# A change to a kernel

A Trainium2 kernel in raw Bass. Each change is traced through the code before it is run; then its result is given, and at the end why.

## The inputs

The reference program's inputs, by name, type and shape:

~~~text
x: float32 [4, 512, 128]
ctx_1024: float32 [4, 77, 128]
L0_xattn_Wq: float32 [128, 128]
L0_xattn_bq: float32 [128]
L0_xattn_Wk: float32 [128, 128]
L0_xattn_bk: float32 [128]
L0_xattn_Wv: float32 [128, 128]
L0_xattn_bv: float32 [128]
L0_xattn_Wo: float32 [128, 128]
L0_xattn_bo: float32 [128]
L0_ffn_w_router: float32 [8, 128]
L0_ffn_Wg: float32 [8, 256, 128]
L0_ffn_Wu: float32 [8, 256, 128]
L0_ffn_Wd: float32 [8, 128, 256]
L0_ffn_sg: float32 [256, 128]
L0_ffn_su: float32 [256, 128]
L0_ffn_sd: float32 [128, 256]
L1_attn_W_qkv: float32 [384, 128]
L1_xattn_ln_media_w: float32 [128]
L1_xattn_ln_media_b: float32 [128]
L1_xattn_ln_lat_w: float32 [128]
L1_xattn_ln_lat_b: float32 [128]
L1_xattn_Wq: float32 [128, 1024]
L1_xattn_bq: float32 [1024]
L1_xattn_Wkv: float32 [128, 2048]
L1_xattn_bkv: float32 [2048]
L1_xattn_Wout: float32 [1024, 128]
L1_xattn_bout: float32 [128]
L1_ffn_cn_w1: float32 [128, 128]
L1_ffn_cn_b1: float32 [128]
L1_ffn_cn_w2: float32 [128, 64]
L1_ffn_cn_b2: float32 [64]
L1_ffn_cn_w3: float32 [64, 32]
L1_ffn_cn_b3: float32 [32]
L1_ffn_cn_w4: float32 [32, 1]
L1_ffn_cn_b4: float32 [1]
L1_ffn_gc_w1: float32 [128, 64]
L1_ffn_gc_b1: float32 [64]
L1_ffn_gc_w2: float32 [64, 32]
L1_ffn_gc_b2: float32 [32]
L1_ffn_gc_w3: float32 [32, 1]
L1_ffn_gc_b3: float32 [1]
L1_ffn_adaptive_range: float32 [1]
~~~

## The kernel

This version passes the check below. Parts that the changes do not touch are left out, as marked.

~~~python
from contextlib import ExitStack
import concourse.bass as bass
from concourse import mybir
F32 = mybir.dt.float32
F32R = mybir.dt.float32r
U32 = mybir.dt.uint32
ACT = mybir.ActivationFunctionType
ALU = mybir.AluOpType
AX = mybir.AxisListType
P = 128
B, S, D = 4, 512, 128
NT = S // P
TILES = B * NT
CK = 77
NH = 16
DH = D // NH
DW = 64
INNER = NH * DW
NHP = NH // 2
HALF = NHP // 2
PAIRS = B * NHP
KEYS = S + CK
KEYS_PAD = KEYS + 1
KB = (KEYS + P - 1) // P
E, HID = 8, 256
EXPERTS = E + 1
HB = HID // P
CYCLES = 3
CHUNKS = (NH * CK + P - 1) // P
HG = 4
HPG = NH // HG
LN_EPS = 1e-5
COS_EPS = 1e-8
L2_EPS = 1e-12
KSUM_EPS = 1e-6
LN_SCALE = 65536.0
SCALE_N = DH ** -0.5
SCALE_W = DW ** -0.5
D_NORMS = [(kind, b) for b in range(4) for kind in ("D", "lat")]
LN_KEYS = ([("A", b) for b in range(B)] + [("media", 0)] + [("B", b) for b in range(B)]
           + [("C", b) for b in range(B)] + D_NORMS
           + [("E", b) for b in range(B)] + [("F", b) for b in range(B)])
LN = {key: n for n, key in enumerate(LN_KEYS)}
def chunk_rows(c):
    return min(P, NH * CK - P * c)
def chunk_heads(c):
    first = P * c // CK
    return first, (P * c + chunk_rows(c) - 1) // CK - first + 1
def value_pieces():
    pieces = []
    for h in range(NH):
        at = CK * h
        while at < CK * (h + 1):
            c = at // P
            end = min(CK * (h + 1), P * (c + 1))
            pieces += [(h, c, at - CK * h, at - P * c, end - at)]
            at = end
    return pieces
# ... lines 59 to 76 left out
LAST_ROUTER = 3
BIAS_ROW = 5
D_INPUT, D_QKV, D_SUMS, D_NORMED = 1, 2, 3, 11
LAST_INPUT = (0, 0, B - 1)
def coupling_groups(c):
    return [range(B)] if c < CYCLES - 1 else [range(2), range(2, B)]
def early_batch(e_all, after):
    b, rest = divmod(e_all - after - EXPERTS + 1, EXPERTS)
    return b if rest == 0 and 0 <= b < B - 1 else None
# ... lines 86 to 129 left out
LA, LV = lane_a_tasks(), lane_v_tasks()
SLOTS = 2 * KB
STEPS = PAIRS
HEAD_SLOTS = {2: 1, 7: 0}
MAX_UNITS = {0: [0], 1: [1, 2], 2: [3, 4], 3: [5, 6], 4: [7], 5: [8, 9]}
OD_STEPS = {(0, 8): (1, 0), (0, 9): (1, 1), (2, 9): (2, 0), (3, 9): (2, 1), (5, 9): (3, 0), (6, 9): (3, 1)}
LAT_STEPS = {1: 1, 4: 2, 7: 3}
NORM_STEPS = {(p, slot): (i, b) for p, b in LAT_STEPS.items() for i, slot in enumerate((1, 3, 4, 6))}
# ... lines 138 to 143 left out
    b, hp = divmod(p, NHP)
# ... lines 145 to 157 left out
def splits(tasks, slot):
    now = [(key, 0) for key in tasks.get(slot, []) if key[0] in ("Q", "K", "Kt")]
    return ([(key, 1) for key in tasks.get(slot - 1, []) if key[0] in ("Q", "K")] + now
            + [(key, 1) for key, _ in now if key[0] == "Kt"])
PROLOGUE = ([("Q", 0), ("K", 0), ("Kt", 0), ("soft",), ("V", 0, 0), ("max", 0), ("max", 1), ("V", 0, 2), ("max", 2), ("max", 3),
             ("V", 0, 4), ("max", 4), ("max", 5), ("V", 0, 6), ("max", 6), ("max", 7), ("V", 0, 8), ("max", 8), ("max", 9),
             ("qT", 2), ("c", 0), ("kv", 2), ("Q", 1), ("qT", 3), ("K", 1), ("kv", 3), ("Kt", 1)])
EPILOGUE = [("yE", B - 1)]
def proj_tasks():
    t = [key for key in PROLOGUE if key[0] not in ("max", "soft", "qT")]
    for p in range(STEPS):
        for slot in range(SLOTS):
            t += step_tasks(p).get(slot, [])
    return {key: n for n, key in enumerate(t + EPILOGUE)}
PJ = proj_tasks()
def decoder(nc, x, ctx, wq0, bq0, wk0, bk0, wv0, bv0, wo0, bo0, w_router, w_g, w_u, w_d, s_g, s_u, s_d, w_qkv,
# ... lines 174 to 176 left out
    with es:
        def sb(name, shape, dt=F32):
            return es.enter_context(nc.sbuf_tensor(name, shape, dt))
        def sem(name):
            return es.enter_context(nc.semaphore(name))
        X_EVEN = sb("X_EVEN", [P, TILES, D])
        x_odd_at = nc.sbuf_base
        X_ODD = sb("X_ODD", [P, TILES, D])
        XS = {"0": X_EVEN, "A": X_ODD, "B": X_EVEN, "C": X_ODD, "D": X_EVEN, "E": X_ODD}
        xt_at = nc.sbuf_base
        XT = sb("XT", [P, B, S])
        Y = sb("Y", [P, B, NT, D])
        big_at = nc.sbuf_base
        BIG = sb("BIG", [P, 6656])
        reg_at = nc.sbuf_base
        REG = sb("REG", [P, 6400])
# ... lines 193 to 195 left out
        MEDT = sb("MEDT", [P, B, KEYS_PAD - S])
# ... lines 197 to 248 left out
        KVB = sb("KVB", [P, B, D + NH])
        qa_at = (nc.sbuf_base + 31) // 32 * 32
        QA = [[sb(f"QA{r}{h}", [P, S], F32R) for h in range(2)] for r in range(3)]
        KA = [[sb(f"KA{r}{h}", [P, KEYS_PAD], F32R) for h in range(2)] for r in range(3)]
        QB = [[sb(f"QB{r}{h}", [P, S], F32R) for h in range(2)] for r in range(3)]
# ... lines 254 to 259 left out
        VXA = sb("VXA", [P, 2 * KB * NH * (DW + 1)])
        VX = VXA[:, 0:KB * NHP * 3 * DW].rearrange("p (j c n d) -> p j c n d", j=KB, c=NHP, n=3)
        NW = HB * EXPERTS * D
# ... lines 263 to 265 left out
        def over(name, at, shape):
            return nc.alloc_sbuf_tensor_at(name, shape, F32R, offset=at)
        UPHI = over("UPHI", reg_at, [P, 2, EXPERTS * HB, P])
        UPLO = over("UPLO", vxa_at, [P, 2, EXPERTS * HB, P])
        XHI = over("XHI", reg_at + 4 * (6400 - 2 * S), [P, 2, S])
        XLO = over("XLO", xt_at, [P, B, S])
        WQHI, WQLO = over("WQHI", big_at + 4 * 5184, [P, INNER]), over("WQLO", wq1_at, [P, INNER])
        MEDHI, MEDLO = over("MEDHI", big_at + 4 * 6208, [P, B, KEYS_PAD - S]), over("MEDLO", medt_at, [P, B, KEYS_PAD - S])
        WKVHI, WKVLO = over("WKVHI", big_at + 4 * 3072, [P, 2 * INNER]), over("WKVLO", reg_at + 4 * (6400 - 2 * INNER), [P, 2 * INNER])
        LATHI, LATLO = over("LATHI", x_odd_at, [P, B, S]), over("LATLO", xt_at, [P, B, S])
        DG = Y[:].rearrange("p b t d -> p b (t d)")
        RBv = BIG[:, 0:2048].rearrange("p (b n) -> p b n", b=B)
        EX = BIG[:, 2048:6144].rearrange("p (r t n) -> p r t n", r=2, t=NT)
        GX = REG[:, 0:1024].rearrange("p (r n) -> p r n", r=2)
        SM = BIG[:, 0:2 * NH * CK].rearrange("p (r n) -> p r n", r=2)
        PT0 = BIG[:, 2560:2560 + 2 * CHUNKS * P].rearrange("p (r c n) -> p r c n", r=2, c=CHUNKS)
        QT0 = vflat[:, 3 * NW:3 * NW + 2048].rearrange("p (b n) -> p b n", b=B)
        ctxT = vflat[:, 3 * NW + 2048:3 * NW + 2048 + B * CK].rearrange("p (b k) -> p b k", b=B)
        ctxn = vflat[0:CK, 3 * NW + 2048 + 2 * B * CK:3 * NW + 2048 + 2 * B * CK + B * D].rearrange("p (b d) -> p b d", b=B)
        KBD = nc.alloc_sbuf_tensor_at("KBD", [P, B, HPG, CK], F32, offset=qa_at)
        VBD = nc.alloc_sbuf_tensor_at("VBD", [P, CHUNKS, B, 3 * (DH + 1)], F32, offset=qa_at + 4 * B * HPG * CK)
        bv1b = BIG[:, 5120:5120 + NHP * P].rearrange("p (c n) -> p c n", c=NHP)
        C0, C0T = Y, XT
        SG = BIG[:, 0:2048].rearrange("p (r n) -> p r n", r=4)
        HX = BIG[:, 2048:5120].rearrange("p (r k n) -> p r k n", r=3, k=HB)
        QD = X_EVEN[:].rearrange("p (b t) n -> p b t n", b=B)
        KD = Y
        VXv = vflat[:, 3 * NW:3 * NW + B * NT * (D + 1)].rearrange("p (b t n) -> p b t n", b=B, t=NT)
        SQ = vflat[:, 3 * NW + B * NT * (D + 1):3 * NW + B * NT * (D + 1) + 2 * NT * D].rearrange("p (a t n) -> p a t n", a=2, t=NT)
        NSQ = 2 * NT * NH
        sums_at = 3 * NW + B * NT * (D + 1) + 2 * NT * D
        SSQ = [vflat[:, sums_at + NSQ * b:sums_at + NSQ * b + NSQ] for b in range(B - 1)] + [BIG[:, 6520:6520 + NSQ]]
        QTD = XT
        LAT, LATT = Y, XT
        PX = BIG[:, 0:2048].rearrange("p (r n) -> p r n", r=4)
        RD = BIG[:, 2048:2048 + S]
        OT = REG[:, 0:NHP * S].rearrange("p (c n) -> p c n", c=NHP)
        wkv1s = REG[:, 6400 - 2 * INNER:6400]
        FS = XT
        H1 = BIG[:, 0:2048].rearrange("p (b n) -> p b n", b=B)
        H2 = BIG[:, 2048:4096].rearrange("p (b n) -> p b n", b=B)
        H3 = BIG[:, 4096:6144].rearrange("p (b n) -> p b n", b=B)
        TH = REG[:, 0:2048].rearrange("p (b n) -> p b n", b=B)
        CP = REG[:, 2048:4096].rearrange("p (b n) -> p b n", b=B)
        PS = es.enter_context(nc.psum_tensor("PS", [P, 8, 512], F32))
        def bank_a(n):
            return PS[:, 4 + n % 2, :]
        def bank_v(n):
            return PS[:, 6 + n % 2, :]
        x_in = [sem(f"x_in{b}") for b in range(B)]
        ctx_in, w0_in, moe_in, qkv_in, perc_in, cn_in, wkv_in = (sem(n) for n in ("ctx_in", "w0_in", "moe_in", "qkv_in", "perc_in", "cn_in", "wkv_in"))
        consts = sem("consts")
        a_full, a_free, v_full, v_free = (sem(n) for n in ("a_full", "a_free", "v_full", "v_free"))
        var_ready, rstd_ready, x_ready = sem("var_ready"), sem("rstd_ready"), sem("x_ready")
        dve_seq, act_seq = sem("dve_seq"), sem("act_seq")
        sq_ready, ss_ready, rn_ready, diag_ready = (sem(n) for n in ("sq_ready", "ss_ready", "rn_ready", "diag_ready"))
        dots_ready, sim_ready, exp_ready = sem("dots_ready"), sem("sim_ready"), sem("exp_ready")
        xr_ready = sem("xr_ready")
        wide_hi, wide_lo, lathi_ready, latlo_ready, med_ready = (sem(n) for n in ("wide_hi", "wide_lo", "lathi_ready", "latlo_ready", "med_ready"))
        uphi_ready, uplo_ready, xhi_ready, xlo_ready = (sem(n) for n in ("uphi_ready", "uplo_ready", "xhi_ready", "xlo_ready"))
        vbd_in, bv1_ready, setup_done = (sem(n) for n in ("vbd_in", "bv1_ready", "setup_done"))
        s0_ready, s0_sub, p0_ready = (sem(n) for n in ("s0_ready", "s0_sub", "p0_ready"))
        dl_ready, etop_ready = sem("dl_ready"), sem("etop_ready")
        g_ready, u_ready, silu_ready, h_ready = (sem(n) for n in ("g_ready", "u_ready", "silu_ready", "h_ready"))
        vx_ones, sqq_ready, ssq_ready, lnorm_ready, pow_ready, qkn_ready, spe_ready, sp_ready, kvb_ready = (
            sem(n) for n in ("vx_ones", "sqq_ready", "ssq_ready", "lnorm_ready", "pow_ready", "qkn_ready", "spe_ready", "sp_ready", "kvb_ready"))
        pj_full, pj_free, hi_ready, twin_ready = (sem(n) for n in ("pj_full", "pj_free", "hi_ready", "twin_ready"))
        mu_full, mu_free, cm_ready = (sem(n) for n in ("mu_full", "mu_free", "cm_ready"))
        c_in = [sem(f"c_in{r}") for r in range(3)]
        sw_ready, pw_ready, pv_ready, on_ready = (sem(n) for n in ("sw_ready", "pw_ready", "pv_ready", "on_ready"))
        ln_ready, rd_ready = sem("ln_ready"), sem("rd_ready")
        gs_ready, coef_ready, state_ready, out_sem = (sem(n) for n in ("gs_ready", "coef_ready", "state_ready", "out_sem"))
        block = es.enter_context(nc.Block())
        N_W0, N_MOE, N_QKV, N_PERC, N_CN = 16 * 8, 16 * 6, 16 * 2, 16 * 10, 16 * 15
        WIDE = ([(wq1s[:, 512 * n:512 * n + 512], WQHI[:, 512 * n:512 * n + 512], WQLO[:, 512 * n:512 * n + 512]) for n in range(2)]
                + [(MEDT[:], MEDHI[:], MEDLO[:])]
                + [(wkv1s[:, 512 * n:512 * n + 512], WKVHI[:, 512 * n:512 * n + 512], WKVLO[:, 512 * n:512 * n + 512]) for n in range(4)])
        N_CONST = 20
        N_VBD = 16 * len(value_pieces())
        N_POOL = 22
        N_E_OPERANDS = 20
        def xtile(k, b):
            return XS[k][:, NT * b:NT * b + NT, :]
        def value_and_ones(j, hp, h, rows):
            return VX[0:rows, j, hp, h:h + 2, :].rearrange("p n d -> p (n d)")
        @block.sync
        def _(sp):
# ... lines 353 to 405 left out
        def _(pool):
# ... lines 407 to 431 left out
            def settled(ins):
                setup[0] += 1
                ins.then_inc(setup_done, 1)
                pool.wait_ge(setup_done, setup[0])
            def last_layers():
                pool.wait_ge(cn_in, N_CN)
                settled(pool.tensor_copy(cn4[0:32, :], w4col[:, 0:1].broadcast_to([32, P])))
                settled(pool.tensor_copy(gn3[:], w4col[:, 1:2].broadcast_to([32, P])))
            def rstd(key):
                n = LN[key]
                rows = CK if key[0] == "media" else P
                pool.wait_ge(var_ready, n + 1)
                pool.tensor_tensor(rs[0:rows, n, :], ve[0:rows, n, :], half_neg[0:rows, 0:NT], ALU.pow).then_inc(rstd_ready, 1)
# ... lines 445 to 462 left out
            def residual0(b):
                pool.wait_ge(a_full, LA["xT", "B", b] + 1)
                pool.tensor_tensor(xtile("A", b), xtile("A", b), CB0[:].unsqueeze(1).broadcast_to([P, NT, D]), ALU.add).then_inc(xr_ready, 1)
            for b in range(B - 1):
                residual0(b)
            def split_x(b):
                pool.wait_ge(xhi_ready, b + 1)
                pool.wait_ge(v_full, LV["router", b] + 1)
                pool.tensor_tensor(XLO[:, b, :], XT[:, b, :], XHI[:, b % 2, :].bitcast(F32), ALU.subtract).then_inc(xlo_ready, 1)
            def split_w(e):
                pool.wait_ge(uphi_ready, e + 1)
                blocks = slice(HB * e, HB * e + HB)
                pool.tensor_tensor(UPLO[:, :, blocks, :], up_weights[:, :, blocks, :], UPHI[:, :, blocks, :].bitcast(F32),
                                   ALU.subtract).then_inc(uplo_ready, 1)
            def split_wide(n):
                whole, lead, rest = WIDE[n]
                pool.wait_ge(wide_hi, n + 1)
                pool.tensor_tensor(rest, whole, lead.bitcast(F32), ALU.subtract).then_inc(wide_lo, 1)
            def split_lat(b):
                pool.wait_ge(lathi_ready, b + 1)
                pool.tensor_tensor(LATLO[:, b, :], LATT[:, b, :], LATHI[:, b, :].bitcast(F32), ALU.subtract).then_inc(latlo_ready, 1)
            rstd(("B", 0))
            for e in range(4):
# ... lines 486 to 494 left out
            def invert(b):
                pool.wait_ge(ssq_ready, b + 1)
                pool.tensor_tensor(SSQ[b], SSQ[b], half_neg[:, 0:1].broadcast_to([P, NSQ]), ALU.pow).then_inc(pow_ready, 1)
# ... lines 498 to 531 left out
            def residual1(b):
                pool.wait_ge(x_ready, LN["lat", b] + 1)
                pool.tensor_tensor(xtile("D", b), xtile("D", b), CB1[:].unsqueeze(1).broadcast_to([P, NT, D]), ALU.add).then_inc(xr_ready, 1)
                pool.wait_ge(xr_ready, B + b + 1)
            def rstd_alone(key):
                rstd(key)
                pool.wait_ge(rstd_ready, LN[key] + 1)
# ... lines 539 to 565 left out
        def _(act):
            def evac(key, dst, rows=P, cols=512, func=ACT.Copy, shape=None, **kw):
                n = LA[key]
                act.wait_ge(a_full, n + 1)
                src = bank_a(n)[0:rows, 0:cols]
                if shape:
                    src = src.rearrange(shape[0], **shape[1])
                act.activation(dst, src, func, **kw).then_inc(a_free, 1)
# ... lines 574 to 590 left out
            def input0(b):
                evac(("xT", "B", b), XT[:, b, :])
            def queries0(b):
                evac(("qT0", b), QT0[:, b, :], func=ACT.Identity, bias=b0s[:, 0:1])
            def exp0(tt):
                act.wait_ge(s0_sub, tt + 1)
                act.activation(SM[:, tt % 2, :], SM[:, tt % 2, :], ACT.Exp, scale=SCALE_N).then_inc(p0_ready, 1)
            def exp_top(b):
                act.wait_ge(dl_ready, b + 1)
                act.activation(etop[:, b, :], dl[:, b, :], ACT.Exp).then_inc(etop_ready, 1)
            input0(0)
            def split_x(b):
                act.wait_ge(a_free, LA["xT", "C", b] + 1)
                if b >= 2:
                    act.wait_ge(u_ready, HB * EXPERTS * (b - 1))
                act.activation(XHI[:, b % 2, :], XT[:, b, :], ACT.Copy).then_inc(xhi_ready, 1)
            def split_w(e):
                if e == 0:
                    act.wait_ge(moe_in, N_MOE)
                blocks = slice(HB * e, HB * e + HB)
                act.activation(UPHI[:, :, blocks, :], up_weights[:, :, blocks, :], ACT.Copy).then_inc(uphi_ready, 1)
# ... lines 612 to 647 left out
            def qkv(b):
                for t in range(NT):
                    n = LA["qkv", b, t]
                    act.wait_ge(a_full, n + 1)
                    act.activation(QD[:, b, t, :], bank_a(n)[:, 0:D], ACT.Copy)
                    act.activation(KD[:, b, t, :], bank_a(n)[:, D:2 * D], ACT.Copy)
                    act.activation(VXv[:, b, t, 0:D], bank_a(n)[:, 2 * D:3 * D], ACT.Copy).then_inc(a_free, 1)
                act.wait_ge(a_free, LA["qkv", b, NT - 1] + 1)
                if b:
                    act.wait_ge(ssq_ready, b)
                act.activation(SQ[:, 0], QD[:, b], ACT.Square).then_inc(sqq_ready, 1)
                act.activation(SQ[:, 1], KD[:, b], ACT.Square).then_inc(sqq_ready, 1)
            def split_wide(n):
                act.activation(WIDE[n][1], WIDE[n][0], ACT.Copy).then_inc(wide_hi, 1)
            for n in range(B * EXPERTS * HB):
                act.wait_ge(g_ready, n + 1)
                if n >= 4:
                    act.wait_ge(h_ready, n - 3)
                act.activation(SG[:, n % 4, :], PS[:, n % 2, :], ACT.Silu).then_inc(silu_ready, 1)
                if n == HB:
                    exp_top(B - 2)
# ... lines 669 to 686 left out
            def soft_exp(b):
                act.wait_ge(qkn_ready, b + 1)
                act.activation(QD[:, b], QD[:, b], ACT.Exp).then_inc(spe_ready, 1)
                act.activation(KD[:, b], KD[:, b], ACT.Exp).then_inc(spe_ready, 1)
            def soft_ln(b):
                act.wait_ge(spe_ready, 2 * b + 2)
                act.activation(QD[:, b], QD[:, b], ACT.Ln, bias=ones[:, 0:1])
                act.activation(KD[:, b], KD[:, b], ACT.Ln, bias=ones[:, 0:1]).then_inc(sp_ready, 1)
            def latents(b):
                evac(("latT", b), LATT[:, b, :], func=ACT.Identity, scale=lnw[:, 2:3], bias=lnw[:, 3:4])
                act.wait_ge(a_free, LA["latT", b] + 1)
                act.activation(LATHI[:, b, :], LATT[:, b, :], ACT.Copy).then_inc(lathi_ready, 1)
# ... lines 699 to 709 left out
            split_wide(4)
            evac(("xT", "D", last), XT[:, last, :])
            qkv(last)
            act.wait_ge(ssq_ready, B)
            act.activation(SSQ[last], SSQ[last], ACT.Ln, scale=LN_SCALE).then_inc(act_seq, 1)
            act.wait_ge(act_seq, 1)
            act.activation(SSQ[last], SSQ[last], ACT.Exp, scale=-0.5, bias=lnb[:]).then_inc(lnorm_ready, 1)
            split_wide(5)
            split_wide(6)
            latents(0)
            def hi(key, h):
                kind, p = key
                r, hp = p % 3, p % NHP
                n = PJ[key]
                own = slice(DW * h, DW * h + DW)
                act.wait_ge(pj_full, n + 1)
                if p >= 3 and kind == "Q" and h == 0:
                    act.wait_ge(sw_ready, SLOTS * (p - 2))
                if kind == "Q":
                    dst, width, bias = QA[r][h][own, :], S, b1s[own, 0, hp:hp + 1]
                elif kind == "K":
                    dst, width, bias = KA[r][h][own, 0:S], S, b1s[own, 1, hp:hp + 1]
                else:
                    dst, width, bias = KA[r][h][own, S:KEYS_PAD], KEYS_PAD - S, b1s[own, 1, hp:hp + 1]
                act.activation(dst, PS[own, 6 + n % 2, 0:width], ACT.Identity, bias=bias).then_inc(hi_ready, 1)
            def lat_lead(b):
                act.wait_ge(pj_free, PJ["latT", b] + 1)
                act.activation(LATHI[:, b, :], LATT[:, b, :], ACT.Copy).then_inc(lathi_ready, 1)
            def head_sums(head):
                h = head % 2
                own, sums = slice(DW * h, DW * h + DW), slice(DW * (1 - h), DW * (1 - h) + DW)
                act.wait_ge(pv_ready, KB * (head + 1))
                if head >= 2:
                    act.wait_ge(on_ready, head - 1)
                act.activation(RD[own, :], PS[sums, 4 + h, :], ACT.Ln).then_inc(ln_ready, 1)
                act.wait_ge(ln_ready, head + 1)
                act.activation(RD[own, :], RD[own, :], ACT.Exp, scale=-1.0).then_inc(rd_ready, 1)
            for key in PROLOGUE:
                if key[0] in ("Q", "K", "Kt"):
                    for h in range(2):
                        hi(key, h)
                elif key[0] == "soft":
                    for b in range(2, B):
                        soft_exp(b)
                    for b in range(2, B):
                        soft_ln(b)
                elif key[0] == "qT":
                    evac(key, QTD[:, key[1], :])
            for p in range(STEPS):
                tasks = step_tasks(p)
                for slot in range(SLOTS):
                    g = SLOTS * p + slot
                    j = slot % KB
                    rows = min(P, KEYS - P * j)
                    act.wait_ge(sw_ready, g + 1)
                    if g >= 4:
                        act.wait_ge(pv_ready, g - 3)
                    act.activation(PX[0:rows, g % 4, :], PS[0:rows, g % 2, :], ACT.Exp, scale=SCALE_W).then_inc(pw_ready, 1)
                    for key, h in splits(tasks, slot):
                        hi(key, h)
                    if slot in HEAD_SLOTS and 2 * p - HEAD_SLOTS[slot] >= 0:
                        head_sums(2 * p - HEAD_SLOTS[slot])
                    if slot == 1 and p - 1 in LAT_STEPS:
                        lat_lead(LAT_STEPS[p - 1])
            head_sums(2 * PAIRS - 1)
            act.wait_ge(on_ready, 2 * PAIRS)
            for b in range(B - 1):
                evac(("xT", "F", b), FS[:, b, :])
# ... lines 778 to 782 left out
            for c, group, layer in [(c, group, layer) for c in range(CYCLES) for group in coupling_groups(c) for layer in range(4)]:
                dst, func, scale, bias = layers[layer]
                for b in group:
                    if (c, layer, b) == LAST_INPUT:
                        evac(("xT", "F", b), FS[:, b, :])
                    if layer == 3 and c:
                        act.wait_ge(state_ready, B * (c - 1) + b + 1)
                    evac(("cn", c, layer, b), dst[:, b, :], func=func, scale=scale, bias=bias)
                if c == 0 and layer < 3:
                    if layer == 2:
                        act.wait_ge(coef_ready, 1)
                    gdst, rows, func, scale, bias = global_layers[layer]
                    evac(("gn", layer), gdst, rows=rows, cols=B, func=func, scale=scale, bias=bias)
        @block.vector
        def _(dve):
            count = [0]
            def link(ins):
                count[0] += 1
                ins.then_inc(dve_seq, 1)
                dve.wait_ge(dve_seq, count[0])
            def norm_stats(key, src, rows=P):
                n = LN[key]
                for t in range(NT):
                    ins = dve.bn_stats(out=st[0:rows, n % 2, t, :], in_=src[0:rows, t, :])
                link(ins)
                for t in range(NT):
                    ins = dve.bn_aggr(out=mv[0:rows, n, t, :], in_=st[0:rows, n % 2, t, :])
                link(ins)
                dve.tensor_scalar_add(ve[0:rows, n, :], mv[0:rows, n, :, 1], LN_EPS).then_inc(var_ready, 1)
            def norm_apply(key, src, dst, rows=P):
                n = LN[key]
                dve.wait_ge(rstd_ready, n + 1)
                for t in range(NT):
                    ins = dve.tensor_scalar(dst[0:rows, t, :], src[0:rows, t, :], mv[0:rows, n, t, 0:1], rs[0:rows, n, t:t + 1],
                                            ALU.subtract, ALU.mult)
                ins.then_inc(x_ready, 1)
            dve.wait_ge(consts, N_CONST)
            dve.tensor_copy(iota[:], topi[:, 0, 0, :])
            dve.tensor_reduce(hm4[:], hmask[:].rearrange("p (g i) -> p i g", g=HG), AX.X, ALU.add)
            link(dve.tensor_scalar_mul(hmask_s[:], hmask[:], SCALE_N))
            for b in range(B):
                dve.wait_ge(sq_ready, NT * (b + 1))
                cols = slice(NT * b, NT * b + NT)
                dve.tensor_scalar_max(ss[:, cols], ss[:, cols], 1e-37).then_inc(ss_ready, 1)
            for b in range(B):
                dve.wait_ge(rn_ready, b + 1)
                dve.tensor_tensor(DG[:, b, :].rearrange("p (t n) -> p t n", t=NT), ident[:].unsqueeze(1).broadcast_to([P, NT, P]),
                                  rn[:, NT * b:NT * b + NT].unsqueeze(2).broadcast_to([P, NT, P]), ALU.mult).then_inc(diag_ready, 1)
            def sims(b):
                for j in range(NT):
                    n = NT * b + j
                    dve.wait_ge(a_free, LA["rb", b] + 1)
                    link(dve.tensor_scalar(GX[:, n % 2, :], RBv[:, b, :], rn[:, n:n + 1], 1.0 / COS_EPS, ALU.mult, ALU.min))
                    dve.wait_ge(dots_ready, n + 1)
                    dve.wait_ge(sq_ready, TILES)
                    if b >= 2:
                        dve.wait_ge(v_full, LV["oA", b - 2] + 1)
                    dve.tensor_tensor(EX[:, b % 2, j, :], PS[:, j, :], GX[:, n % 2, :], ALU.mult).then_inc(sim_ready, 1)
            def out_a(b):
                n = LV["oA", b]
# ... lines 843 to 879 left out
            def max_sub(tt):
                r = tt % 2
                dve.wait_ge(s0_ready, tt + 1)
                scores = PS[:, 0:HG, 0:HPG * CK].rearrange("p a (h k) -> p a h k", k=CK)
                top0 = mx0[:, r, :].rearrange("p (a h) -> p a h", a=HG)
                link(dve.tensor_reduce(top0, scores, AX.X, ALU.max))
                if tt >= 2:
                    dve.wait_ge(a_full, LA["pT", tt - 2, 2] + 1)
                dve.tensor_tensor(SM[:, r, :].rearrange("p (a h k) -> p a h k", a=HG, h=HPG), scores,
                                  top0.unsqueeze(3).broadcast_to([P, HG, HPG, CK]), ALU.subtract).then_inc(s0_sub, 1)
            def y_b(b):
                n = LV["yB", b]
                dve.wait_ge(v_full, n + 1)
                dve.wait_ge(xr_ready, b + 1)
                dve.tensor_tensor(Y[:, b], bank_v(n).rearrange("p (t d) -> p t d", t=NT), xtile("A", b), ALU.add).then_inc(v_free, 1)
                dve.wait_ge(v_free, n + 1)
                norm_stats(("B", b), Y[:, b])
            def divide0(tt):
                b, t = divmod(tt, NT)
                n = LV["pv0", tt]
                dve.wait_ge(v_full, n + 1)
                o = bank_v(n)[:, 0:NH * (DH + 1)].rearrange("p (h d) -> p h d", h=NH)
                link(dve.reciprocal(r0[:, tt % 2, :], o[:, :, DH]))
                dve.tensor_tensor(C0[:, b, t, :].rearrange("p (h d) -> p h d", h=NH), o[:, :, 0:DH],
                                  r0[:, tt % 2, :].unsqueeze(2).broadcast_to([P, NH, DH]), ALU.mult).then_inc(v_free, 1)
            def route(b):
                n = LV["router", b]
# ... lines 907 to 911 left out
                link(ins)
                dve.tensor_tensor(dl[:, b, :], top[:, b, :, 1], top[:, b, :, 0], ALU.subtract).then_inc(dl_ready, 1)
                for t in range(NT):
                    ins = dve.max_index(topi[:, b, t, :], top[:, b, t, :], lg[:, b, t, :])
# ... lines 916 to 947 left out
            def gate(n):
                e_all, k = divmod(n, HB)
                dve.wait_ge(silu_ready, n + 1)
                dve.wait_ge(u_ready, n + 1)
                if e_all >= 3:
                    dve.wait_ge(v_full, LV["down", (e_all - 3) // EXPERTS, (e_all - 3) % EXPERTS] + 1)
                dve.tensor_tensor(HX[:, e_all % 3, k, :], PS[:, 2 + n % 2, :], SG[:, n % 4, :], ALU.mult).then_inc(h_ready, 1)
            def sum_squares(b):
                dve.wait_ge(sqq_ready, 2 * b + 2)
                link(dve.tensor_reduce(SSQ[b], SQ.rearrange("p a t (h d) -> p (a t h) d", d=DH), AX.X, ALU.add))
                dve.tensor_scalar_max(SSQ[b], SSQ[b], L2_EPS ** 2).then_inc(ssq_ready, 1)
            def scale_qk(b):
                if b < B - 1:
                    dve.wait_ge(pow_ready, b + 1)
                else:
                    dve.wait_ge(lnorm_ready, 1)
                for a, x in enumerate((QD, KD)):
                    x = x[:, b].rearrange("p t (h d) -> p (t h) d", d=DH)
                    ins = dve.tensor_tensor(x, x, SSQ[b][:, NT * NH * a:NT * NH * (a + 1)].unsqueeze(2).broadcast_to([P, NT * NH, DH]), ALU.mult)
                ins.then_inc(qkn_ready, 1)
# ... lines 968 to 1009 left out
            def gather_kv(b, kv, freed, n):
                dve.tensor_tensor(KVB[:, b, 0:D].rearrange("p (h d) -> p h d", h=NH), kv[:, 0:D].rearrange("p (h d) -> p h d", h=NH),
                                  hmask_s[:].unsqueeze(2).broadcast_to([P, NH, DH]), ALU.mult)
                dve.tensor_scalar_add(kse[:, b:b + 1], kv[:, D:D + 1], KSUM_EPS).then_inc(freed, 1)
                dve.wait_ge(freed, n + 1)
                dve.tensor_scalar_mul(KVB[:, b, D:D + NH], hmask[:], kse[:, b:b + 1]).then_inc(kvb_ready, 1)
            def quotient_d(b, h, bank):
                o = bank[:, 0:2 * (D + NH)].rearrange("p (t n) -> p t n", t=2)
                rec = eq[:, :, :, :].rearrange("p a t e -> p (a t e)")[:, 0:2 * NH].rearrange("p (t h) -> p t h", t=2)
                link(dve.reciprocal(rec, o[:, :, D:D + NH]))
                for t in range(2):
                    ins = dve.tensor_tensor(Y[:, b, 2 * h + t, :].rearrange("p (h d) -> p h d", h=NH),
                                            o[:, t, 0:D].rearrange("p (h d) -> p h d", h=NH),
                                            rec[:, t, :].unsqueeze(2).broadcast_to([P, NH, DH]), ALU.mult)
                return ins
            def apply_d(key):
                kind, b = key
                if kind == "D":
                    norm_apply(key, Y[:, b], xtile("D", b))
                else:
                    norm_apply(key, xtile("D", b), LAT[:, b])
            def latent_norm(i, b):
                if i == 0:
                    link(dve.tensor_tensor(Y[:, b], Y[:, b], xtile("C", b), ALU.add))
                    norm_stats(("D", b), Y[:, b])
                elif i == 1:
                    apply_d(("D", b))
                elif i == 2:
                    dve.wait_ge(x_ready, LN["D", b] + 1)
                    norm_stats(("lat", b), xtile("D", b))
                else:
                    apply_d(("lat", b))
# ... lines 1042 to 1056 left out
            def lo(key, h):
                kind, p = key
                r, hp = p % 3, p % NHP
                n = PJ[key]
                dve.wait_ge(hi_ready, 6 * p + {"Q": 0, "K": 2, "Kt": 4}[kind] + h + 1)
                rows, other = slice(DW * h, DW * h + DW), slice(DW * (1 - h), DW * (1 - h) + DW)
                if kind == "Q":
                    lead, dst, width, bias = QA[r][h][rows, :], QA[r][h][other, :], S, b1s[rows, 0, hp:hp + 1]
                elif kind == "K":
                    lead, dst, width, bias = KA[r][h][rows, 0:S], KBt[r][h][rows, 0:S], S, b1s[rows, 1, hp:hp + 1]
                else:
                    width = KEYS_PAD - S
                    lead, dst, bias = KA[r][h][rows, S:KEYS_PAD], KBt[r][h][rows, S:KEYS_PAD], b1s[rows, 1, hp:hp + 1]
                ins = dve.scalar_tensor_tensor(dst, PS[rows, 6 + n % 2, 0:width], bias, lead.bitcast(F32), ALU.add, ALU.subtract)
                if h == 1:
                    ins.then_inc(pj_free, 1)
            def value(key):
# ... lines 1074 to 1084 left out
                dve.tensor_copy(VX[0:rows, j, HALF * half:HALF * half + HALF, 0:3:2, :],
                                PS[0:rows, 6 + n % 2, :].rearrange("p (c n d) -> p c n d", c=HALF, n=2)).then_inc(pj_free, 1)
            def c_rows(key):
                p = key[1]
                n = PJ[key]
                dve.wait_ge(pj_full, n + 1)
                if p >= 2:
                    dve.wait_ge(c_in[(p - 2) % 3], 32 * ((p - 2) // 3 + 1))
                dve.tensor_scalar_mul(crow[:, p % 2, :], PS[0:2 * NT, 6 + n % 2, 0:P], -1.0).then_inc(pj_free, 1)
            def task(key):
                kind = key[0]
# ... lines 1096 to 1100 left out
                elif kind == "kv":
                    dve.wait_ge(pj_full, n + 1)
                    gather_kv(key[1], PS[:, 6 + n % 2, :], pj_free, n)
                elif kind == "oD":
                    _, b, h = key
                    dve.wait_ge(pj_full, n + 1)
                    quotient_d(b, h, PS[:, 6 + n % 2, :]).then_inc(pj_free, 1)
                    dve.wait_ge(pj_free, n + 1)
                elif kind == "latT":
                    dve.wait_ge(pj_full, n + 1)
                    dve.tensor_scalar(LATT[:, key[1], :], PS[:, 6 + n % 2, :], lnw[:, 2:3], lnw[:, 3:4], ALU.mult, ALU.add).then_inc(pj_free, 1)
                else:
                    b = key[1]
                    dve.wait_ge(pj_full, n + 1)
                    dve.wait_ge(xr_ready, B + b + 1)
                    dve.tensor_tensor(Y[:, b], PS[:, 6 + n % 2, :].rearrange("p (t d) -> p t d", t=NT), xtile("D", b), ALU.add).then_inc(pj_free, 1)
            def maxima(p, u):
                h, m = divmod(u, 5)
                g = 10 * p + u
                dve.wait_ge(mu_full, g + 1)
                if m < NT:
                    dve.tensor_reduce(mxm[:, p % 2, h, m:m + 1], PS[:, 2 + g % 2, :], AX.X, ALU.max).then_inc(mu_free, 1)
                else:
                    dve.tensor_reduce(mxt[:, p % 2, h, :], PS[:, 2 + g % 2, 0:NT * (KEYS_PAD - S)].rearrange("p (t k) -> p t k", t=NT),
                                      AX.X, ALU.max).then_inc(mu_free, 1)
                    dve.wait_ge(mu_free, g + 1)
                    dve.tensor_tensor(cmx[:, p % 2, h, :], mxm[:, p % 2, h, :], mxt[:, p % 2, h, :], ALU.max).then_inc(cm_ready, 1)
            def head_out(head):
                p, h = divmod(head, 2)
                b, hp = divmod(p, NHP)
                own = slice(DW * h, DW * h + DW)
                dve.wait_ge(rd_ready, head + 1)
                if b and hp == 0:
                    dve.wait_ge(pj_full, PJ["yE", b - 1] + 1)
                dve.tensor_tensor(OT[own, hp, :], PS[own, 4 + h, :], RD[own, :], ALU.mult).then_inc(on_ready, 1)
            for key in PROLOGUE:
                if key[0] == "max":
                    maxima(0, key[1])
                elif key[0] in ("Q", "K", "Kt"):
                    for h in range(2):
                        lo(key, h)
                elif key[0] in ("soft", "qT"):
                    continue
                else:
                    task(key)
            for p in range(STEPS):
                tasks = step_tasks(p)
                for slot in range(SLOTS):
                    if p + 1 < PAIRS:
                        for u in MAX_UNITS.get(slot, []):
                            maxima(p + 1, u)
                    if slot - 1 in HEAD_SLOTS and 2 * p - HEAD_SLOTS[slot - 1] >= 0:
                        head_out(2 * p - HEAD_SLOTS[slot - 1])
                    for key, h in splits(tasks, slot - 1):
                        lo(key, h)
                    if (p, slot) in NORM_STEPS:
                        latent_norm(*NORM_STEPS[p, slot])
                    if p % NHP == 1 and p > 1:
                        b = p // NHP - 1
                        if slot == 7:
                            dve.wait_ge(pj_free, PJ["yE", b] + 1)
                            norm_stats(("E", b), Y[:, b])
                        elif slot == 8:
                            norm_apply(("E", b), Y[:, b], xtile("E", b))
                    for key in tasks.get(slot, []):
# ... lines 1166 to 1179 left out
            dve.wait_ge(a_free, LA["gn", 2] + 1)
            link(dve.tensor_scalar(cB[:], gth[:], ar1[:], 0.7, ALU.mult, ALU.mult))
            link(dve.tensor_scalar_add(cB[:], cB[:], 0.1))
            def back(b):
                n = LV["back", b]
                dve.wait_ge(v_full, n + 1)
                dve.tensor_tensor(Y[:, b], bank_v(n).rearrange("p (t d) -> p t d", t=NT), xtile("E", b), ALU.add).then_inc(v_free, 1)
                dve.wait_ge(v_free, n + 1)
                norm_stats(("F", b), Y[:, b])
                if b:
                    norm_apply(("F", b - 1), Y[:, b - 1], xtile("0", b - 1))
            for c in range(CYCLES):
                for b in range(B):
# ... lines 1193 to 1195 left out
                    dve.wait_ge(a_free, LA["cn", c, 3, b] + 1)
                    link(dve.tensor_scalar(CP[:, b, :], TH[:, b, :], cA[:], cB[:, b:b + 1], ALU.mult, ALU.add))
                    n = LV["twist", c, b]
                    dve.wait_ge(v_full, n + 1)
                    dve.tensor_tensor(CP[:, b, :], CP[:, b, :], bank_v(n), ALU.mult).then_inc(v_free, 1)
                    dve.wait_ge(v_free, n + 1)
                    dve.tensor_tensor(FS[:, b, :], FS[:, b, :], CP[:, b, :], ALU.add).then_inc(state_ready, 1)
# ... lines 1203 to 1206 left out
        def _(pe):
            def lane_a(key, emit):
                n = LA[key]
                if n >= 2:
                    pe.wait_ge(a_free, n - 1)
                emit(bank_a(n)).then_inc(a_full, 1)
            def lane_v(key, emit):
                n = LV[key]
                if n >= 2:
                    pe.wait_ge(v_free, n - 1)
                emit(bank_v(n)).then_inc(v_full, 1)
            def mm(dst, lhsT, rhs, start=True, stop=True, **kw):
                return pe.matmul(dst, lhsT, rhs, start=start, stop=stop, **kw)
            def product(dst, a_hi, a_lo, b_hi, b_lo):
                mm(dst, a_hi, b_hi, stop=False)
                mm(dst, a_hi, b_lo, start=False, stop=False)
                return mm(dst, a_lo, b_hi, start=False)
            def transposes(srcs, rows=P):
                def emit(bank):
                    for n, src in enumerate(srcs):
                        ins = pe.transpose(bank[0:src.shape[1], rows * n:rows * n + rows], src, ident[0:rows, 0:rows])
                    return ins
                return emit
            def tiles_of(x3):
                return [x3[:, t, :] for t in range(NT)]
# ... lines 1232 to 1235 left out
            def dots(b):
                pe.wait_ge(diag_ready, b + 1)
                lane_a(("rb", b), lambda bank: mm(bank, ones[:], DG[:, b, :]))
                pe.wait_ge(a_free, LA["xT", "A", b] + 1)
                for j in range(NT):
                    if b:
                        pe.wait_ge(sim_ready, NT * (b - 1) + j + 1)
                    mm(PS[:, j, :], XT[:, b, P * j:P * j + P], XT[:, b, :]).then_inc(dots_ready, 1)
            def out_a(b):
                pe.wait_ge(exp_ready, NT * (b + 1))
                def emit(bank):
                    for i in range(NT):
                        for j in range(NT):
                            ins = mm(bank[:, P * i:P * i + P], EX[:, b % 2, j, P * i:P * i + P], XS["0"][:, NT * b + j, :],
                                     start=j == 0, stop=j == NT - 1)
                    return ins
                lane_v(("oA", b), emit)
# ... lines 1253 to 1258 left out
                def v0(bank):
                    for b in range(B):
                        ins = mm(bank[0:CK, D * b:D * b + D], ctxT[:, b, :], wv0s[:])
                    return ins
# ... lines 1263 to 1271 left out
            def input0(b):
                pe.wait_ge(x_ready, LN["A", b] + 1)
                lane_a(("xT", "B", b), transposes(tiles_of(xtile("A", b))))
            def queries0(b):
                pe.wait_ge(a_free, LA["xT", "B", b] + 1)
                lane_a(("qT0", b), lambda bank: mm(bank, wq0s[:], XT[:, b, :]))
            def input_c(b):
                pe.wait_ge(x_ready, LN["B", b] + 1)
                lane_a(("xT", "C", b), transposes(tiles_of(xtile("B", b))))
            def route(b):
                pe.wait_ge(a_free, LA["xT", "C", b] + 1)
                pe.wait_ge(qkv_in, N_QKV)
                def router(bank):
                    for t in range(NT):
                        ins = mm(bank[:, E * t:E * t + E], XT[:, b, P * t:P * t + P], wrT[:])
                    return ins
                lane_v(("router", b), router)
            def scores0(tt):
                b, t = divmod(tt, NT)
                pe.wait_ge(a_free, LA["qT0", b] + 1)
                if tt:
                    pe.wait_ge(s0_sub, tt)
                else:
                    pe.wait_ge(v_free, LV["k0",] + 1)
                for g in range(HG):
                    rows = slice(P // HG * g, P // HG * (g + 1))
                    ins = mm(PS[:, g, 0:HPG * CK], QT0[rows, b, P * t:P * t + P], KBD[rows, b].rearrange("p h k -> p (h k)"))
                ins.then_inc(s0_ready, 1)
            def turn0(tt):
                pe.wait_ge(p0_ready, tt + 1)
                for g in range(3):
                    lane_a(("pT", tt, g), transposes([SM[:, tt % 2, P * c:P * c + chunk_rows(c)] for c in range(4 * g, min(4 * g + 4, CHUNKS))]))
            def weigh0(tt):
                b = tt // NT
                pe.wait_ge(a_free, LA["pT", tt, 2] + 1)
                if tt == 0:
                    pe.wait_ge(vbd_in, N_VBD)
                def emit(bank):
                    for c in range(CHUNKS):
                        rows, (first, n) = chunk_rows(c), chunk_heads(c)
                        ins = mm(bank[:, (DH + 1) * first:(DH + 1) * (first + n)], PT0[0:rows, tt % 2, c, :], VBD[0:rows, c, b, 0:(DH + 1) * n],
                                 start=c == 0, stop=c == CHUNKS - 1, skip_group_check=True)
                    return ins
                lane_v(("pv0", tt), emit)
            def c_t(b):
                pe.wait_ge(v_free, LV["pv0", NT * b + NT - 1] + 1)
                lane_a(("cT", b), transposes([C0[:, b, t, :] for t in range(NT)]))
            def y_b(b):
                pe.wait_ge(a_free, LA["cT", b] + 1)
                def emit(bank):
                    for t in range(NT):
                        ins = mm(bank[:, P * t:P * t + P], C0T[:, b, P * t:P * t + P], wo0s[:])
                    return ins
                lane_v(("yB", b), emit)
# ... lines 1326 to 1354 left out
            def up(e_all):
# ... lines 1356 to 1361 left out
                for k in range(HB):
                    n = HB * e_all + k
                    if n >= 2:
                        pe.wait_ge(silu_ready, n - 1)
                    product(PS[:, n % 2, :], UPHI[:, 0, HB * e + k, :], UPLO[:, 0, HB * e + k, :], *parts).then_inc(g_ready, 1)
                    if n >= 2:
                        pe.wait_ge(h_ready, n - 1)
                    product(PS[:, 2 + n % 2, :], UPHI[:, 1, HB * e + k, :], UPLO[:, 1, HB * e + k, :], *parts).then_inc(u_ready, 1)
            def down(e_all):
                b, e = divmod(e_all, EXPERTS)
                pe.wait_ge(h_ready, HB * (e_all + 1))
                def emit(bank):
                    for t in range(NT):
                        for k in range(HB):
                            ins = mm(bank[:, P * t:P * t + P], HX[:, e_all % 3, k, P * t:P * t + P], wdT[:, HB * e + k, :],
                                     start=k == 0, stop=k == HB - 1)
                    return ins
                lane_v(("down", b, e), emit)
            def bias_row():
                pe.wait_ge(bv1_ready, 1)
                pe.wait_ge(perc_in, N_PERC)
                def emit(bank):
                    for c in range(NHP):
                        ins = mm(bank[:, 0:D], bv1b[:, c, :], wout1s[:, c, :], start=c == 0, stop=c == NHP - 1)
                    return ins
                lane_v(("cb1",), emit)
            def input_d(b):
                pe.wait_ge(x_ready, LN["C", b] + 1)
                lane_a(("xT", "D", b), transposes(tiles_of(xtile("C", b))))
            def qkv(b):
                pe.wait_ge(a_free, LA["xT", "D", b] + 1)
                pe.wait_ge(vx_ones, 1)
                for t in range(NT):
                    lane_a(("qkv", b, t), lambda bank: mm(bank[:, 0:3 * D], XT[:, b, P * t:P * t + P], wqkvT[:].rearrange("p k n -> p (k n)")))
# ... lines 1396 to 1412 left out
            def turn_q(b):
                pe.wait_ge(sp_ready, b + 1)
                lane_a(("qT", b), transposes([QD[:, b, t, :] for t in range(NT)]))
            def sum_kv(b, bank):
                for t in range(NT):
                    ins = mm(bank[:, 0:D + 1], KD[:, b, t, :], VXv[:, b, t, :], start=t == 0, stop=t == NT - 1)
                return ins
            def latents(b):
                pe.wait_ge(x_ready, LN["lat", b] + 1)
                lane_a(("latT", b), transposes(tiles_of(LAT[:, b])))
            def half_d(b, h, bank):
                for t in range(2):
                    tt = 2 * h + t
                    ins = mm(bank[:, (D + NH) * t:(D + NH) * (t + 1)], QTD[:, b, P * tt:P * tt + P], KVB[:, b, :])
                return ins
# ... lines 1428 to 1454 left out
            def pv(g):
# ... lines 1456 to 1461 left out
                if j == 0 and head >= 2:
                    pe.wait_ge(on_ready, head - 1)
                if j == 0 and h == 0 and hp == 0:
                    pe.wait_ge(pj_free, PJ["V", b, 2 * KB - 2] + 1)
                if j == 0 and h == 0 and hp == HALF:
                    pe.wait_ge(pj_free, PJ["V", b, 2 * KB - 1] + 1)
                mm(PS[:, 4 + h, :], value_and_ones(j, hp, h, rows), PX[0:rows, g % 4, :], start=j == 0, stop=j == KB - 1).then_inc(pv_ready, 1)
            def max_unit(p, u):
                h, m = divmod(u, 5)
# ... lines 1471 to 1476 left out
                if m < NT:
                    mm(PS[:, 2 + g % 2, :], QA[r][h][:, P * m:P * m + P], KA[r][h][:, 0:S]).then_inc(mu_full, 1)
                else:
                    w = KEYS_PAD - S
# ... lines 1481 to 1483 left out
            def task(key):
# ... lines 1485 to 1524 left out
                else:
                    b = key[1]
                    pe.wait_ge(on_ready, 2 * NHP * (b + 1))
                    for t in range(NT):
                        for c in range(NHP):
# ... lines 1530 to 1552 left out
            def input_f(b):
                pe.wait_ge(x_ready, LN["E", b] + 1)
                lane_a(("xT", "F", b), transposes(tiles_of(xtile("E", b))))
            pe.wait_ge(on_ready, 2 * PAIRS)
            for b in range(B - 1):
                input_f(b)
# ... lines 1559 to 1562 left out
            def back(b):
                pe.wait_ge(state_ready, B * (CYCLES - 1) + b + 1)
                lane_v(("back", b), transposes([FS[:, b, P * t:P * t + P] for t in range(NT)]))
# ... lines 1566 to 1594 left out
_INS = ["x", "ctx_1024", "L0_xattn_Wq", "L0_xattn_bq", "L0_xattn_Wk", "L0_xattn_bk", "L0_xattn_Wv", "L0_xattn_bv",
# ... lines 1596 to 1601 left out
def kernel(**inputs):
# ... lines 1603 to 1607 left out
    def blocks(w):
        return w.reshape(-1, P, w.shape[-1]).transpose(1, 0, 2)
# ... lines 1610 to 1618 left out
    for name in _INS:
# ... lines 1620 to 1622 left out
        args.append(nc.dram_tensor(f"in_{name}", a.shape, mybir.dt.from_np(a.dtype), kind="ExternalInput").ap())
    args.append(nc.dram_tensor("out", (B, S, D), F32, kind="ExternalOutput").ap())
# ... lines 1625 to 1628 left out
~~~

## The check

Each version is built for the chip and then run in the instruction-level simulator with its race detector on. The run must end, and the outputs must be finite and agree with the reference within bounds. A version can fail by a data race, a semaphore race, a deadlock, NaN or inf, wrong values, a read of memory that it has not written, or a refusal by the build. The simulator fills memory that was never written with NaN and refuses most reads of bytes that still belong to an earlier tile.

## Change 1, to the kernel above

~~~diff
--- before.py
+++ after.py
@@ -298,7 +298,7 @@
         QTD = XT
         LAT, LATT = Y, XT
         PX = BIG[:, 0:2048].rearrange("p (r n) -> p r n", r=4)
-        RD = BIG[:, 2048:2048 + S]
+        RD = BIG[:, 2048:2048 + 2 * S].rearrange("p (r n) -> p r n", r=2)
         OT = REG[:, 0:NHP * S].rearrange("p (c n) -> p c n", c=NHP)
         wkv1s = REG[:, 6400 - 2 * INNER:6400]
         FS = XT
@@ -737,13 +737,13 @@
                 act.activation(LATHI[:, b, :], LATT[:, b, :], ACT.Copy).then_inc(lathi_ready, 1)
             def head_sums(head):
                 h = head % 2
-                own, sums = slice(DW * h, DW * h + DW), slice(DW * (1 - h), DW * (1 - h) + DW)
+                sums = slice(DW * (1 - h), DW * (1 - h) + DW)
                 act.wait_ge(pv_ready, KB * (head + 1))
                 if head >= 2:
                     act.wait_ge(on_ready, head - 1)
-                act.activation(RD[own, :], PS[sums, 4 + h, :], ACT.Ln).then_inc(ln_ready, 1)
+                act.activation(RD[sums, 0, :], PS[sums, 4 + h, :], ACT.Ln).then_inc(ln_ready, 1)
                 act.wait_ge(ln_ready, head + 1)
-                act.activation(RD[own, :], RD[own, :], ACT.Exp, scale=-1.0).then_inc(rd_ready, 1)
+                act.activation(RD[sums, 0, :], RD[sums, 0, :], ACT.Exp, scale=-1.0).then_inc(rd_ready, 1)
             for key in PROLOGUE:
                 if key[0] in ("Q", "K", "Kt"):
                     for h in range(2):
@@ -1128,11 +1128,13 @@
             def head_out(head):
                 p, h = divmod(head, 2)
                 b, hp = divmod(p, NHP)
-                own = slice(DW * h, DW * h + DW)
+                own, sums = slice(DW * h, DW * h + DW), slice(DW * (1 - h), DW * (1 - h) + DW)
                 dve.wait_ge(rd_ready, head + 1)
+                link(dve.tensor_tensor(RD[sums, 1, :], PS[sums, 4 + h, :], RD[sums, 0, :], ALU.mult))
+                link(dve.scalar_tensor_tensor(RD[own, 1, :], RD[sums, 1, :], 2.0, RD[sums, 0, :], ALU.subtract, ALU.mult))
                 if b and hp == 0:
                     dve.wait_ge(pj_full, PJ["yE", b - 1] + 1)
-                dve.tensor_tensor(OT[own, hp, :], PS[own, 4 + h, :], RD[own, :], ALU.mult).then_inc(on_ready, 1)
+                dve.scalar_tensor_tensor(OT[own, hp, :], PS[own, 4 + h, :], -1.0, RD[own, 1, :], ALU.mult, ALU.mult).then_inc(on_ready, 1)
             for key in PROLOGUE:
                 if key[0] == "max":
                     maxima(0, key[1])
~~~

### Trace

1. The diff, in order.
 - View: `RD` grows from BIG columns 2048:2560 to 2048:3072, as two rows of 512.
 - ACT `head_sums`: Ln and Exp now write `RD[sums, 0, :]` instead of `RD[own, :]`. `ln_ready` and `rd_ready` counts are kept.
 - DVE `head_out`: two linked operations are added (`dve_seq`). They read `PS[sums, 4 + h, :]` and RD row 0, and write RD row 1 in both halves.
 - DVE final operation: becomes `scalar_tensor_tensor` with -1.0 and `RD[own, 1, :]`. It still increments `on_ready` once.

2. Does the added row, BIG columns 2560:3072, hold anything live? PX is 0:2048. `WKVHI` sits at `big_at + 4 * 3072`, so it begins exactly where RD ends and runs to 5120. `WQHI` is 5184:6208, `MEDHI` starts at 6208, and `SSQ[3]` is 6520:6648. OT and `wkv1s` are in REG. No printed attention-phase view enters 2560:3072. No allocation grows.

3. Which older tenants used it? Of the printed views, EX, SM, PT0 and HX. HX slot 0 is 2048:3072, and its last reader is PE in `down`. The first row 1 write waits for `rd_ready` 1. That follows ACT's `act.wait_ge(pv_ready, KB * (head + 1))`, namely 5, a later matmul on PE. The Trainium skill's TensorE page has matmuls completing in program order, so the HX reads are over. The later tenant H2 is written by ACT after `act.wait_ge(on_ready, 2 * PAIRS)` = 64, which covers the last head's final operation.

4. Are the sums on the partitions named? `value_and_ones` takes blocks h:h+2 of (value, ones, value). For h=0 the outputs are values at 0:64 and sums at 64:128; for h=1 the reverse. `sums` is 64:128 for h=0 and 0:64 for h=1, which matches.

5. Arithmetic: with s the sum and r = exp(-ln s), row 1 in `sums` is s·r. The second operation gives (s·r - 2)·r in `own`, which is -(2 - s·r)·r. The operand order agrees with `lo`, where (PS + bias) - lead is formed. The final operation gives (PS · -1) · (-(2 - s·r)·r), a refined quotient with the right sign. For s·r near 1 nothing overflows.

6. Operand rules: the first operation has one PSUM input and one SBUF input, so the single-PSUM-input rule holds. The second has two SBUF inputs, both starting at 64 or both at 0, so they share a start quadrant. Its output starts in the other half, as `lo` does for `QA[r][h][other, :]`. The last has one PSUM input and one SBUF input on the same partitions. The constants are fp32 immediates. All widths are 512 on 64 partitions.

7. Read-after-write: head 0: ACT writes `RD[64:128, 0]`, and Ln to Exp is closed by `ln_ready` 1. DVE waits `rd_ready` 1, writes `RD[64:128, 1]` and `link` waits. It then writes `RD[0:64, 1]`, `link` waits, and it reads it. Every new value is read after a semaphore wait.

8. Can ACT overwrite row 0 too early? Head 1 writes `RD[0:64, 0]`, which head 0's DVE work never touches. Head 2 writes `RD[64:128, 0]` again after `on_ready` >= 1, the end of head 0. Middle, head 30: `on_ready` 29 means heads 0 to 28 are done, and head 28 is the last with that half. Head 63 waits for 62, so head 61 is done.

9. Can DVE overwrite row 1 too early? Head 0's final operation reads `RD[0:64, 1]`; head 1's first operation writes `RD[0:64, 1]`. `head_out(0)` is at step 0 slot 8 and `head_out(1)` at step 1 slot 3. `maxima(2, 2)` and other work with waits lies between or near. The thinnest case is step 31: head 61 at slot 3, head 62 at slot 8, with no `maxima`. In front of head 62's `rd_ready` 63, `head_sums` itself waits only for `on_ready` 61, which by itself does not cover head 61.

10. That last pair is a write after a read on one queue. The PSUM page calls the queue strict FIFO, and the VectorE page has the next operation not start until the pipe empties; its stale-data warning concerns a read after a write. The reader has consumed its elements before the later writer begins, so this is order by the engine rather than by a semaphore. It closes, with some residual doubt.

11. PSUM banks: `PS[sums, 4 + h]` is now read by DVE after ACT's Ln on that bank has completed (`rd_ready`). Head 1's Ln reads bank 5 while DVE is on bank 4. PE reopens bank 4 for head 2 only after `pe.wait_ge(on_ready, head - 1)`, which is 1, and `on_ready` comes from the last of the three operations. No collision appears.

12. Waiting cycle: `link` increments its own counter and waits for that count, so it cannot block. The `yE` wait keeps its place before the OT write. No printed line on another engine waits on `dve_seq`. Lines of `step_tasks`, `task` and `value` are left out; the printed order does not depend on them.

13. Weighing: no fault is found. The riskiest new access is the rewrite of `RD[sums, 1, :]` by the next head after the previous head's final read, closed by DVE's in-order queue with `dve.wait_ge(rd_ready, head + 1)` ahead of it. The forecast is that the version passes.

Verdict before the run: it passes the check (chance of passing: 84 in 100).

### Result

The version failed with a data race.

~~~text
RaceCondition: Single-core race (core 0)
WRITE(BIG) without proper synchronization with prior op READ(BIG) which is DVE instruction #1634, but this WRITE is only synchronized with DVE instructions through #1633.
Prior Instruction I-6700 : DVE TensorScalarPtr wait:S[dve_seq]>=279 out=[dt.float32@REG_set+3584:[[6400, 64], [1, 512]]] in=[dt.float32@PS_set+2048:[[4096, 64], [1, 512]], -1, dt.float32@BIG_set+2560:[[6656, 64], [1, 512]]] op0=AluOpType.mult reverse0=False op1=AluOpType.mult reverse1=False apply_transpose=False is_tensor_scalar_addr=False is_scalar_tensor_tensor=True is_tensor_tensor_scan=False negate_second_output=False  update:S[on_ready]++1
Current Instruction I-6702 : DVE TensorTensor wait:S[rd_ready]>=64 out=[dt.float32@BIG_set+2560:[[6656, 64], [1, 512]]] in=[dt.float32@PS_set+2560:[[4096, 64], [1, 512]], dt.float32@BIG_set+2048:[[6656, 64], [1, 512]]] op=AluOpType.mult  update:S[dve_seq]++1
~~~

## Trying a fix

The prior operation, I-6700, is DVE instruction #1634: head 62's final `scalar_tensor_tensor`, reading `RD[own, 1, :]` at BIG column 2560 and incrementing `on_ready`. The current one, I-6702, is head 63's first `tensor_tensor`, writing `RD[sums, 1, :]` there. For h=0 `own` is partitions 0:64, and for h=1 `sums` is also 0:64. I-6702 waits for `rd_ready` 64, but ACT's Ln for head 63 needed only `on_ready` 62. The last `link` covers DVE only through #1633. The added write of row 1 set this off, and queue order, on which step 10 relied, does not satisfy the check. A repair can make that write wait for the previous head's `on_ready` increment. One wait in `head_out` covers every pair of heads, including 61 and 62, and both rewritten halves.

~~~diff
--- before.py
+++ after.py
@@ -1131,4 +1131,6 @@
                 own, sums = slice(DW * h, DW * h + DW), slice(DW * (1 - h), DW * (1 - h) + DW)
                 dve.wait_ge(rd_ready, head + 1)
+                if head:
+                    dve.wait_ge(on_ready, head)
                 link(dve.tensor_tensor(RD[sums, 1, :], PS[sums, 4 + h, :], RD[sums, 0, :], ALU.mult))
                 link(dve.scalar_tensor_tensor(RD[own, 1, :], RD[sums, 1, :], 2.0, RD[sums, 0, :], ALU.subtract, ALU.mult))
~~~

Before head n, exactly n final operations have incremented `on_ready`, all earlier on DVE, so the wait for n is reachable and proves that the previous read of row 1 is complete. Later increments follow the wait on the same engine. Row 0 is covered by ACT's existing wait, and H2 is written only after `on_ready` 64. The remaining risk is a later fault hidden by this stop, or the numerical bounds; both look small. Chance of passing: 93 in 100.

The patched version passed the check.

The passing run confirms that waiting for the previous head's `on_ready` satisfies the check on both halves of row 1; it does not cover a chip, where the patched version was not run. The patch cures the fault and keeps both added operations. It gives up only the freedom to start a head's first operation before the previous head's last one completes. No other printed place needs the same repair.

## Why change 1 failed

The deciding rule comes from the message: under this race detector, queue order alone does not order a DVE write after an earlier DVE read. Before the change DVE only read RD, and ACT rewrote a half two heads later, behind `act.wait_ge(on_ready, head - 1)`.

For a chip the matter is open. The Trainium skill's PSUM page gives a strict FIFO, but the VectorE page says that an operation that is not held starts earlier.

The trace in hindsight. Steps 9, 10 and 13 went wrong. Step 3 also has a slip that decided nothing: it lists SM among the older tenants of BIG columns 2560:3072, but SM is `BIG[:, 0:2 * NH * CK]` and ends at column 2464. Step 9 found the right reuse and the right gap in `on_ready`, but called heads 61 and 62 "the thinnest case". The printed `2 * p - HEAD_SLOTS[slot - 1]` gives `head_out(62)` at slot 8 of the last step, so only head 63 remains, likely in the left-out lines after the loop. The check did not report heads 61 and 62; waits in between likely protected them.

Step 10 closed the gap with "order by the engine rather than by a semaphore". It assumed that the race detector accepts this, and left out the page's statement that a next operation that is not held starts earlier. The printed kernel itself links dependent DVE operations by semaphore.

Step 13 named `rd_ready` as part of the closure, although step 9 had noted that ACT's own `on_ready` wait in front of it lags behind.

The question that finds the fault is how many heads apart a half of each row is reused: two for row 0, which ACT still writes, but one for row 1, which DVE writes.

To carry over. When a change makes DVE write a scratch row that the previous iteration's last DVE operation reads, find a wait that proves that operation complete, through its own increment or one ordered after it, and check the final pair after the loop. Under this race detector, DVE queue order does not close the reuse.
